# Two gated cross-attention layers, each followed by top-two mixture-of-experts blocks

A Trainium2 kernel in raw Bass, and a series of changes to it. Each change is traced through the code, then its result is given.

The kernel runs a software pipeline over STEPS, from -1 to NB + 3, with KT = 12 slots kt in each step, so that keys, scores, attention, experts and the final update of X belong to different batches in one step. PE writes its results into PSUM tensors such as pKV, pST, pMX, pO, pFH and pFY; the scalar engine evacuates keys and values and computes exponentials, the vector engine evacuates pFH and pFY and takes maxima, and gpsimd forms low-order parts, normalisation and the sums of expert products. pFY and pFH are each shared by many short uses: the tables fy_uses and fh_uses list them by step and kt, PE raises fy_ready or fh_ready for each, the evacuation raises fy_free or fh_free, and upto turns a use into the count to wait for. Expert products go to ysc, the weighted sums to acc, and the end of an odd step adds them into one slot of X and raises x_done. All order between engines comes from counted semaphore waits.

## The inputs

The reference program's inputs, by name, type and shape:

~~~text
x: float32 [16, 56, 128]
ctx_1024: float32 [16, 1500, 128]
mask_BxSxS2_ik1: int32 [16, 56, 1500]
g_xattn: float32 [2]
g_ffn: float32 [2]
L0_xattn_Wq: float32 [128, 128]
L0_xattn_bq: float32 [128]
L0_xattn_Wk: float32 [128, 128]
L0_xattn_bk: float32 [128]
L0_xattn_Wv: float32 [128, 128]
L0_xattn_bv: float32 [128]
L0_xattn_Wo: float32 [128, 128]
L0_xattn_bo: float32 [128]
L0_ffn_gate_w: float32 [128, 8]
L0_ffn_w1: float32 [8, 128, 512]
L0_ffn_b1: float32 [8, 512]
L0_ffn_w2: float32 [8, 512, 128]
L0_ffn_b2: float32 [8, 128]
L1_xattn_wq_kernel: float32 [128, 128]
L1_xattn_wq_bias: float32 [128]
L1_xattn_wk_kernel: float32 [128, 128]
L1_xattn_wk_bias: float32 [128]
L1_xattn_wv_kernel: float32 [128, 128]
L1_xattn_wv_bias: float32 [128]
L1_xattn_wo_kernel: float32 [128, 128]
L1_xattn_wo_bias: float32 [128]
L1_ffn_gate_W: float32 [128, 8]
L1_ffn_W1: float32 [8, 128, 64]
L1_ffn_b1: float32 [8, 64]
L1_ffn_W2: float32 [8, 64, 128]
L1_ffn_b2: float32 [8, 128]
L1_ffn_Ws1: float32 [128, 64]
L1_ffn_bs1: float32 [64]
L1_ffn_Ws2: float32 [64, 128]
L1_ffn_bs2: float32 [128]
L1_ffn_route_scale: float32 []
~~~

## The kernel

This version passes the check below. Parts that the changes do not touch are left out, as marked.

~~~python
from contextlib import ExitStack
import concourse.bass as bass
from concourse import mybir
ALU = mybir.AluOpType
ACT = mybir.ActivationFunctionType
AX = mybir.AxisListType
F32 = mybir.dt.float32
F16 = mybir.dt.float16
I32 = mybir.dt.int32
LAYERS = 2
B, S, D, S2 = 16, 56, 128, 1500
H = 16
HD = D // H
PAIRS = H // 2
PR = 2 * HD
G = B // 2
T = 2 * S
NB = LAYERS * B
KT, KP = 12, 125
CH, CW = 3, 500
KPC = CW // KP
KW = 128
VW = PR + 2
MASK0 = 3 * PR
SHIFT0 = MASK0 + S
ROWS = SHIFT0 + 2
SHIFT0_L0 = 3 * PR
ROWS_L0 = SHIFT0_L0 + 2
HALF = 64
HP = PAIRS // 2
SHW = CW // 2
RING = 4
NMAX = CH * PAIRS
MAXES_PER_KT = NMAX // KT
E_LAG = 3
AV_LAG = E_LAG + 2
QK_SCALE = 4.0
EXP_SCALE = 1.0 / (QK_SCALE * QK_SCALE * float(HD) ** 0.5)
BIG = 32768.0
EPS = 1e-5
E0, F0C = 8, 4
E1, F1 = 8, 64
NE = 8
COLS = {}
# ... lines 45 to 50 left out
NCOLS = _at
BO, GX, GF, RS, NBC = 0, 2 * D, 2 * D + 2, 2 * D + 4, 2 * D + 5
def has_k(s):
    return -1 <= s <= NB - 2
def has_v(s):
    return 0 <= s <= NB - 1
def has_m(s):
    return 0 <= s <= NB - 1
def has_q(s):
    return s % 2 == 1 and -1 <= s <= NB - 3
def has_a(s):
    return s % 2 == 1 and 3 <= s <= NB + 1
def has_f(s):
    return s % 2 == 0 and 4 <= s <= NB + 2
def has_end(s):
    return s % 2 == 1 and 5 <= s <= NB + 3
def has_mask(s):
    return s == 4 or s % 2 == 0 and B <= s <= NB - 4
def sums_last(s):
    return s == NB + 1
def ends(s):
    return s == NB + 3
def is_batch(n):
    return 0 <= n < NB
def layer_of(n):
    return n // B
def tile_at(kt, lag):
    return (1, kt - lag) if kt >= lag else (2, kt - lag + KT)
def kv_uses(s):
    uses = []
# ... lines 81 to 84 left out
        uses += [(first, "v0", 1), (first + 1, "v1", 1), (10, "v2", 1)]
    return uses
def fh_uses(s):
    uses = []
    if has_q(s):
        uses += [(2, "qT", 2), (3, "q", 2)] if s < 0 else [(4, "qT", 2), (6, "q", 2)]
    if has_a(s):
        uses += [(10, "h0", 1), (11, "h1", 1)]
    if has_f(s) and layer_of(s - 3) == 0:
        uses += [(e - 2, f"h{e}", 1) for e in range(2, 8)]
    return uses
def fy_uses(s):
    uses = []
    if has_m(s - 1):
        uses.append((0, "ct", 1))
    if has_end(s) and not sums_last(s):
        uses += [(1, "y2", 0), (2, "y3", 1), (4, "yb", 1)]
    if is_batch(s - 2):
        uses.append((5, "sum", 1))
    if sums_last(s):
        uses += [(5, "y0", 0), (5, "y1", 1), (6, "yb", 1)]
    if has_a(s):
        uses += [(7, "y", 1)] + [(7, "y2", 0), (7, "y3", 1)] * sums_last(s) + [(9, "xT", 1), (10, "lg", 1)]
    if has_f(s):
        uses.append((7, "gT", 1))
    if has_f(s) and not sums_last(s + 1):
        uses += [(10, "y0", 0), (10, "y1", 1)]
    return sorted(uses, key=lambda u: u[0])
def issued_before(uses, s, kt):
    if kt > 0:
        return [(0, u[1]) for u in uses(s) if u[0] == kt - 1]
    return [(1, u[1]) for u in uses(s - 1) if u[0] == KT - 1]
# ... lines 117 to 127 left out
def before(uses, s, freed=False):
    return sum(u[2] if freed else 1 for t in range(-1, s) for u in uses(t))
def upto(uses, s, name, freed=False):
    n = before(uses, s, freed)
    for u in uses(s):
        n += u[2] if freed else 1
        if u[1] == name:
            return n
    raise KeyError((s, name))
# ... lines 137 to 151 left out
def pool_links(s):
    n = 0
    if has_q(s):
        n += 3
    if is_batch(s - 2):
        n += 1
    if has_a(s):
        n += 2
    if has_end(s) and not ends(s):
        n += 3
    return n
def opens_layer(n):
    return n in (B, B + 1)
def b_total(n, c):
    return sum(96 if layer_of(t) == 0 else 80 if opens_layer(t) and c == CH - 1 else 64 for t in range(n + 1))
def q_total(n):
    return sum(96 if layer_of(t) == 0 else 64 if opens_layer(t) else 48 for t in range(n + 1))
def qexp_total(n):
    return sum(32 if layer_of(t) == 0 else 16 for t in range(n % 2, n + 1, 2))
# ... lines 171 to 173 left out
    def at(self, f):
        return f(self.s)
STEPS = range(-1, NB + 4)
# ... lines 177 to 179 left out
def build(nc, x, ctxT, mask, wpack, bqrow, bcast, wo, bvc, w1_0, w2_0, b2_0, w1_1, w2_1, b2_1, ws2, bs1, out):
    with ExitStack() as ctx:
        def sb(name, shape, dt=F32):
            return ctx.enter_context(nc.sbuf_tensor(name, shape, dt))
        def ps(name, shape):
            return ctx.enter_context(nc.psum_tensor(name, shape, F32))
        def sem(name):
            return ctx.enter_context(nc.semaphore(name))
        W = sb("W", [128, NCOLS])
# ... lines 189 to 211 left out
        X = sb("X", [T, G * D])
        C = sb("C", [128, S2])
# ... lines 214 to 223 left out
        V = sb("V", [128, 2, KT, PAIRS, VW])
        P = sb("P", [128, RING, PAIRS * T])
# ... lines 226 to 248 left out
        OM = sb("OM", [128, 2, T])
        rden = sb("rden", [128, T])
        ON = sb("ON", [128, 2, 2, S])
        XF = sb("XF", [T, D])
# ... lines 253 to 265 left out
        HR = sb("HR", [128, E0 * F0C, T])
# ... lines 267 to 319 left out
        def apart(eng):
            eng.sem_inc(passed, 1)
# ... lines 322 to 326 left out
        def xg(g):
            return X[:, D * (g % G):D * (g % G + 1)]
# ... lines 329 to 342 left out
        def _(sp):
# ... lines 344 to 460 left out
            run_steps(step)
            sp.wait_ge(x_done, 2 * G - 1)
            sp.dma_start(out[0:(G - 1) * T, :].rearrange("(g t) d -> t g d", g=G - 1),
                         X[:, 0:(G - 1) * D].rearrange("t (g d) -> t g d", g=G - 1)).then_inc(stored, 16)
            sp.wait_ge(x_done, 2 * G)
            sp.dma_start(out[(G - 1) * T:, :], X[:, (G - 1) * D:]).then_inc(stored, 16)
            sp.wait_ge(stored, 32)
        @block.gpsimd
        def _(pool):
# ... lines 470 to 491 left out
            def low_part(st, c):
                if not has_k(st.s):
                    return
                cols = slice(c * CW, (c + 1) * CW)
                pool.wait_ge(kv_free, st.at(lambda s: upto(kv_uses, s, f"k{c}", True)))
                apart(pool)
                if st.s >= 0:
                    pool.wait_ge(kop_in[c], b_total(st.s, c))
                    apart(pool)
                nc.gpsimd.tensor_copy(khi[:, cols], kfull[:, c, :]).then_inc(khi_done, 1)
                pool.wait_ge(khi_done, st.at(lambda s: CH * (s + 1) + c + 1))
                nc.gpsimd.tensor_tensor(klo[:, cols], kfull[:, c, :], khi[:, cols], ALU.subtract).then_inc(klo_done, 1)
            def expert_low(st, i):
                if st.s in (2, 3):
                    e = 4 * (st.s - 2) + i
                    pool.wait_ge(w1_hi, e + 1)
                    apart(pool)
                    nc.gpsimd.tensor_tensor(w1lo[:, e, :], w1raw[:, raw_columns(e)], w1hi[:, e, :], ALU.subtract
                                            ).then_inc(w1_split, 1)
            def mask_part(st, c):
                if has_q(st.s) and st.s + 1 >= B:
                    cols = slice(c * CW, (c + 1) * CW)
                    pool.wait_ge(kop_in[c], b_total(st.s, c))
                    apart(pool)
                    nc.gpsimd.tensor_copy(maskop[:, cols], maskraw[:, cols]).then_inc(maskop_done, 1)
            def step(st):
                s = st.s
                linked = [0]
                def link(ins):
                    linked[0] += 1
                    ins.then_inc(pool_link, 1)
                    pool.wait_ge(pool_link, links_before(s) + linked[0])
                if has_q(s):
                    pool.wait_ge(statq_done, q_count(s) + 1)
                    apart(pool)
                    link(nc.gpsimd.tensor_scalar(veq[:, :], mvq[:, 1:2], EPS, None, ALU.add))
                    link(nc.gpsimd.tensor_tensor(rsq[:, :], veq[:, :], mhalf[:, :], ALU.pow))
                    if s + 1 >= B:
                        pool.wait_ge(keep_done, mask_count(s) + 1)
                        apart(pool)
                    link(nc.gpsimd.tensor_tensor(rkq[:, :], rsq[:, :], keep[:, :], ALU.mult))
                    if s >= 1:
                        pool.wait_ge(fh_ready, upto(fh_uses, s - 2, "qT"))
                        apart(pool)
                    nc.gpsimd.tensor_scalar(xnq[:, :], xg((s + 1) // 2), mvq[:, 0:1], rkq[:, :],
                                            ALU.subtract, ALU.mult).then_inc(xnq_done, 1)
                low_part(st, 0)
                expert_low(st, 0)
                mask_part(st, 0)
                low_part(st, 1)
                expert_low(st, 1)
                mask_part(st, 1)
                if is_batch(s - 2):
                    l = layer_of(s - 2)
                    pool.wait_ge(fy_free, upto(fy_uses, s, "sum", True))
                    apart(pool)
                    if s >= 4:
                        pool.wait_ge(fy_ready, upto(fy_uses, s - 2 + (s + 1) % 2, "y"))
                        apart(pool)
                    link(nc.gpsimd.tensor_tensor(OM[:, s % 2, :], OM[:, s % 2, :], rden[:, :], ALU.mult))
                    nc.gpsimd.tensor_tensor(ON[:, :, s % 2, :], OM[:, s % 2, :].rearrange("p (r q) -> p r q", r=2),
                                            bvE[:, l, :].unsqueeze(2).broadcast_to([128, 2, S]),
                                            ALU.add).then_inc(on_done, 1)
                mask_part(st, 2)
                low_part(st, 2)
                expert_low(st, 2)
                expert_low(st, 3)
                if has_a(s):
# ... lines 560 to 563 left out
                    if s >= 5:
                        pool.wait_ge(fy_ready, upto(fy_uses, s - 2, "xT"))
                        apart(pool)
                    nc.gpsimd.tensor_scalar(xnf[:, :], XF[:, :], mvf[:, 0:1], rsf[:, :],
                                            ALU.subtract, ALU.mult).then_inc(xnf_done, 1)
                if has_end(s) and not ends(s):
                    pool.wait_ge(fy_free, upto(fy_uses, s if sums_last(s) else s - 1, "y1", True))
                    apart(pool)
                    y0, y1 = ysc[:, 0, 0:2, :], ysc[:, 1, 0:2, :]
                    link(nc.gpsimd.tensor_tensor(y0, y0, ysc[:, 0, 2:4, :], ALU.add))
                    pool.wait_ge(fy_free, upto(fy_uses, s, "y3", True))
                    apart(pool)
                    link(nc.gpsimd.tensor_tensor(y1, y1, ysc[:, 1, 2:4, :], ALU.add))
                    link(nc.gpsimd.tensor_tensor(y0, y0, y1, ALU.add))
                    nc.gpsimd.tensor_tensor(acc[:, 1, :], ysc[:, 0, 0, :], ysc[:, 0, 1, :], ALU.add).then_inc(ysum_done, 1)
                if has_mask(s):
                    pool.wait_ge(mask_in, 16 * (maskraw_count(s) + 1))
                    apart(pool)
                    nc.gpsimd.tensor_scalar(maskraw[:, :], maskin[:, :], 0, -BIG, ALU.is_equal, ALU.mult
                                            ).then_inc(mask_done, 1)
                assert linked[0] == pool_links(s), (s, linked[0], pool_links(s))
                if s <= NB - 3:
                    for c in range(CH):
                        cols = slice(c * CW, (c + 1) * CW)
                        if c == 0:
                            pool.wait_ge(c_in, st.at(lambda s: 16 * (s + 2)))
                            apart(pool)
                        if s >= 0:
                            pool.wait_ge(kv_ready, st.at(lambda s: upto(kv_uses, s, f"v{c}")))
                            apart(pool)
                        nc.gpsimd.tensor_copy(Chi[:, s % 2, cols], C[:, cols]).then_inc(chi_done, 1)
# ... lines 595 to 599 left out
        def _(act):
# ... lines 601 to 604 left out
            for h in range(2):
                act.dma_start(bq_row[:, HALF * h:HALF * (h + 1)].rearrange("o (r p) -> o r p", r=PR),
                              bqrow[:, 0:D].rearrange("o (r h p) -> h o r p", r=PR, h=2)[h]).then_inc(bias_in, 16)
            act.dma_start(bq_row[:, D:], bqrow[:, D:]).then_inc(bias_in, 16)
            for c in range(CH):
                cols = slice(c * CW, (c + 1) * CW)
                act.wait_ge(c0_in[c], 16)
                nc.scalar.activation(Chi[:, 0, cols], C[:, cols], ACT.Copy).then_inc(init_chi, 1)
                if c == 0:
                    act.wait_ge(init_k, 2)
                    nc.scalar.activation(w("wk0").rearrange("d (h r p) -> d h r p", r=PR, h=2),
                                         w("wq0").rearrange("d (r h p) -> d h r p", r=PR, h=2), ACT.Copy).then_inc(init_q, 1)
            def early_loads(s, kt):
                if s == -1 and kt == 5:
                    act.wait_ge(fh_free, upto(fh_uses, s, "q", True))
                    queries(act, 0)
                if s == 0 and kt == 0:
                    act.wait_ge(init_p, 2)
                    for b in range(2):
                        for h in range(2):
# ... lines 625 to 628 left out
                if s == -1 and kt == 8:
                    act.wait_ge(init_w, 4)
                    for g in range(4):
                        rows = slice(32 * g, 32 * g + PR)
                        act.dma_start(woE[rows, :, :, :], wo.rearrange("l (r g i) n -> g i l r n", r=2, g=4)[g]
                                      ).then_inc(wo_in, 16)
                        act.dma_start(bvE[rows, :, :], bvc.rearrange("l g i r -> g i l r")[g]).then_inc(wo_in, 16)
                if s == 0 and kt == 11:
                    act.wait_ge(bc_in, 16)
                    nc.scalar.activation(gains[:, :], bc[:, GX:GX + 4], ACT.Tanh).then_inc(init_a, 1)
            def exps(st, kt, h):
                back, tile = tile_at(kt, E_LAG)
                if not is_batch(st.s - back):
                    return
                slot = tile % RING
                act.wait_ge(st_ready, st.at(lambda s: 2 * (KT * (s - back) + tile) + h + 1))
                if h == 0 and (st.s > back or tile >= RING):
                    act.wait_ge(av_done, st.at(lambda s: KT * (s - back) + tile - RING + 1))
                nc.scalar.activation(P[0:KP, slot, h * 4 * T:(h + 1) * 4 * T], pST[0:KP, h, 0:4 * T], ACT.Exp,
                                     scale=EXP_SCALE).then_inc(exp_done, 1)
            def gelus(s):
                act.wait_ge(fh_free, before(fh_uses, s + 1, True))
                if layer_of(s - 3) == 0:
                    for part in range(4):
                        two = HR[:, 2 * F0C * part:2 * F0C * (part + 1), :]
                        nc.scalar.activation(two, two, ACT.Gelu).then_inc(gelu_done, 1)
                else:
                    nc.scalar.activation(HR[:, 0:4, :], HR[:, 0:4, :], ACT.Gelu).then_inc(gelu_done, 1)
                    nc.scalar.activation(HR[0:F1, 4, :], HR[0:F1, 4, :], ACT.Gelu).then_inc(gelu_done, 1)
            def step(st):
                s = st.s
                def evacuate(kt):
                    for use in [u[1] for u in kv_uses(s) if u[0] == kt]:
                        c = int(use[1])
                        act.wait_ge(kv_ready, st.at(lambda s: upto(kv_uses, s, use)))
                        if use[0] == "k":
                            if s >= 0:
                                act.wait_ge(klo_done, st.at(lambda s: CH * s + c + 1))
                            else:
                                act.wait_ge(init_b, 1)
                            nc.scalar.activation(kfull[:, c, :], pKV[:, 0:CW], ACT.Identity,
                                                 bias=bkp[:, 0:1] if s + 1 < B else w("bk1"), scale=1.0).then_inc(kv_free, 1)
                        else:
                            if s >= 2:
                                act.wait_ge(av_done, st.at(lambda s: KT * (s - 1)))
                            nc.scalar.activation(
                                V[0:KP, s % 2, 4 * c:4 * c + 4, :, 0:PR].rearrange("k t p i -> k (t p) i"),
                                pKV[0:KP, :].rearrange("k (m i) -> k m i", i=PR), ACT.Copy).then_inc(kv_free, 1)
                for kt in range(KT):
                    side_by_side = has_m(s) and layer_of(s) == 0
                    if has_f(s) and kt == 10:
                        evacuate(kt)
                    early_loads(s, kt)
                    exps(st, kt, 0)
                    if not side_by_side and not (has_f(s) and kt == 10):
                        evacuate(kt)
                    exps(st, kt, 1)
                    if side_by_side and not (has_f(s) and kt == 10):
                        evacuate(kt)
                    if s in (2, 3) and kt in (1, 3, 5, 7):
                        e = 4 * (s - 2) + kt // 2
                        act.wait_ge(w1_in[e], 16)
                        nc.scalar.activation(w1hi[:, e, :], w1raw[:, raw_columns(e)], ACT.Copy).then_inc(w1_hi, 1)
                    if kt == 0 and has_q(s) and s + 1 >= B:
                        act.wait_ge(mask_done, st.at(lambda s: mask_count(s) + 1))
                        nc.scalar.activation(masksink, maskraw[:, :], ACT.Copy, accum_out=masksum[:, :]
                                             ).then_inc(masksum_done, 1)
                    if kt == 11 and has_a(s):
                        act.wait_ge(logit_done, st.at(lambda s: a_count(s) + 1))
                        if layer_of(s - 2) == 0:
                            nc.scalar.activation(ge[:, :], lg[:, :], ACT.Exp, bias=lneg[:, :], scale=1.0
# ... lines 700 to 708 left out
        def _(dve):
# ... lines 710 to 742 left out
            def key_bias():
                dve.wait_ge(bias_in, 16 * 5)
                nc.vector.tensor_scalar(bkp[:, :], bkp[:, :], QK_SCALE, None, ALU.mult).then_inc(init_b, 1)
            def other_weights():
                dve.wait_ge(w_in, 16)
# ... lines 748 to 753 left out
            def masks():
                dve.wait_ge(init_p, 13)
                nc.vector.memset(gate[:, NE:NE + 1], 1.0).then_inc(init_l, 1)
                ig = ident[:, :].rearrange("p (g i) -> p g i", g=4)
                for k, (a, b) in enumerate(((0, HD), (HD, PR), (PR, PR + 1), (PR + 1, VW))):
# ... lines 759 to 771 left out
            def step(st):
                s = st.s
                linked = [0]
                def link(ins, alone=False):
                    linked[0] += 1
                    k = linked[0]
                    ins.then_inc(dve_link, 1)
                    dve.wait_ge(dve_link, st.at(lambda s: links_before(s) + k))
                    if alone:
                        apart(dve)
# ... lines 782 to 785 left out
                def hidden(back, use):
                    e, t = int(use[1]), s - back
                    ready(fh_ready, fh_uses, back, use)
                    if layer_of(t - 2 if has_a(t) else t - 3) == 0:
                        nc.vector.tensor_tensor(
                            HR[:, F0C * e:F0C * (e + 1), :], pFH[:, 0:F0C * T].rearrange("p (c t) -> p c t", c=F0C),
                            w("b1_0")[:, F0C * e:F0C * (e + 1)].unsqueeze(2).broadcast_to([128, F0C, T]),
                            ALU.add).then_inc(fh_free, 1)
                    elif e == 0:
                        nc.vector.tensor_tensor(
                            HR[:, 0:4, :], pFH[:, 0:4 * T].rearrange("p (c t) -> p c t", c=4),
                            w("b1_1").unsqueeze(2).broadcast_to([128, 4, T]), ALU.add).then_inc(fh_free, 1)
                    else:
                        nc.vector.tensor_scalar(HR[0:F1, 4, :], pFH[0:F1, 0:T], bs1b[:, 0:1], None, ALU.add
# ... lines 800 to 821 left out
                def from_fy(back, use):
                    ready(fy_ready, fy_uses, back, use)
                    l = layer_of(s - back - 2)
                    if use == "ct":
                        if s > 1:
                            dve.wait_ge(shift_in, 32 * (s - 1))
                        nc.vector.tensor_copy(ct[:, :], pFY[0:2 * PAIRS, 0:T // 2].bitcast(F16)).then_inc(fy_free, 1)
                    elif use == "sum":
                        if s > 2:
                            dve.wait_ge(on_done, st.at(lambda s: s - 2))
                        nc.vector.reciprocal(rden[:, :], pFY[:, 0:T]).then_inc(fy_free, 1)
                    elif use == "y":
                        if s >= 5:
                            dve.wait_ge(xnf_done, a_count(s))
                            dve.wait_ge(fy_ready, upto(fy_uses, s - 2, "xT"))
                        nc.vector.scalar_tensor_tensor(out=xnf[:, :], in0=pFY[0:T, 0:D], scalar=gains[0:T, l:l + 1],
                                                       in1=xg((s - back - 3) // 2), op0=ALU.mult, op1=ALU.add
                                                       ).then_inc(fy_free, 1)
                        freed(fy_free, fy_uses, back, use)
                        link(nc.vector.tensor_tensor(XF[:, :], xnf[:, :], tbo[:, l, :], ALU.add))
                        link(nc.vector.bn_stats(stf[:, :], XF[:, :]), alone=True)
                        nc.vector.bn_aggr(mvf[:, :], stf[:, :]).then_inc(statf_done, 1)
                    elif use == "xT":
                        if l == 0:
                            link(nc.vector.tensor_copy(xnfT[:, :], pFY[:, 0:T]))
                            link(nc.vector.tensor_copy(xfhi[:, :], pFY[:, 0:T]))
                            nc.vector.tensor_tensor(xflo[:, :], pFY[:, 0:T], xfhi[:, :], ALU.subtract).then_inc(fy_free, 1)
                        else:
                            nc.vector.tensor_copy(xnfT[:, :], pFY[:, 0:T]).then_inc(fy_free, 1)
                    elif use == "lg":
                        nc.vector.tensor_copy(lg[:, :], pFY[0:T, 0:NE]).then_inc(fy_free, 1)
                        freed(fy_free, fy_uses, back, use)
                        if l == 0:
                            link(nc.vector.tensor_reduce(lmax[:, :], lg[:, :], AX.X, ALU.max))
                        nc.vector.tensor_scalar(lneg[:, :], lmax[:, :] if l == 0 else lg[:, 0:1], -1.0, None,
                                                ALU.mult).then_inc(logit_done, 1)
                    elif use == "gT":
                        nc.vector.tensor_copy(gateT[:, :], pFY[0:NE + 1, 0:T]).then_inc(fy_free, 1)
                    elif use == "yb":
                        l = layer_of(s - 4)
                        nc.vector.scalar_tensor_tensor(out=acc[:, 0, :], in0=pFY[0:T, 0:D], scalar=gains[0:T, 2 + l:3 + l],
                                                       in1=XF[:, :], op0=ALU.mult, op1=ALU.add).then_inc(fy_free, 1)
                    elif use in ("y1", "y3"):
                        k = int(use[1]) // 2
                        nc.vector.tensor_tensor(ysc[:, k, :, :], pFY[0:T, 0:4 * D].rearrange("t (e d) -> t e d", e=4),
                                                gate[:, 4 * k:4 * k + 4].unsqueeze(2).broadcast_to([T, 4, D]),
                                                ALU.mult).then_inc(fy_free, 1)
                def shares(kt):
                    p = ge if layer_of(s - 3) == 0 else gp
                    if kt == 1:
                        dve.wait_ge(gexp_done, a_count(s))
                        if layer_of(s - 3) == 1:
                            link(nc.vector.tensor_scalar(g1[:, :], ge[:, :], 1.0, None, ALU.add))
                            link(nc.vector.reciprocal(g2[:, :], g1[:, :]))
                            link(nc.vector.tensor_scalar(gp[:, :], g2[:, :], bc[0:T, RS:RS + 1], None, ALU.mult))
                    if kt == 2:
                        link(nc.vector.max(out=top[:, :], in_=p[:, :]))
                    if kt == 3:
                        link(nc.vector.memset(top[:, 2:8], -1.0e30))
                        link(nc.vector.match_replace(out=rest[:, :], in_to_replace=top[:, :], in_values=p[:, :], imm_value=0.0))
                    if kt == 4:
                        link(nc.vector.tensor_tensor(gden[:, :], top[:, 0:1], top[:, 1:2], ALU.add))
                        link(nc.vector.tensor_tensor(gsp[:, :], p[:, :], rest[:, :], ALU.subtract))
                    if kt == 5:
                        link(nc.vector.reciprocal(grd[:, :], gden[:, :]))
                        nc.vector.tensor_scalar(gate[:, 0:NE], gsp[:, :], grd[:, :], None, ALU.mult).then_inc(gate_done, 1)
                def largest(m):
                    c, i = divmod(m, PAIRS)
                    p = HP * (1 - m % 2) + i // 2 if layer_of(s) == 0 else i
                    nc.vector.tensor_reduce(mx[:, s % 2, c, p:p + 1], pMX[0:T, m % 2, 0:CW], AX.X, ALU.max
                                            ).then_inc(max_done, 1)
                if s == 3:
                    dve.wait_ge(f_in, 16 * 4)
                for kt in range(KT):
# ... lines 896 to 899 left out
                    if kt == 0 and has_m(s - 1):
                        dve.wait_ge(max_done, st.at(lambda s: NMAX * s))
                        link(nc.vector.tensor_reduce(m8[:, :], mx[:, (s - 1) % 2, :, :].rearrange("t c p -> t p c"), AX.X, ALU.max))
                        if s > 1:
                            dve.wait_ge(fy_ready, st.at(lambda s: upto(fy_uses, s - 1, "ct")))
                        mh = m8[:, :].rearrange("t (h p) -> t h p", h=2)
                        link(nc.vector.tensor_scalar(cc[:, :, 0, :], mh, 1.0 / BIG, None, ALU.mult))
                        nc.vector.scalar_tensor_tensor(out=cc[:, :, 1, :], in0=cc[:, :, 0, :], scalar=-BIG, in1=mh,
                                                       op0=ALU.mult, op1=ALU.add).then_inc(cc_ready, 1)
                    for back, use in issued_before(fy_uses, s, kt):
                        from_fy(back, use)
                    for back, use in issued_before(fh_uses, s, kt):
                        from_fh(back, use)
                    if kt == AV_LAG and is_batch(s - 2):
                        dve.wait_ge(av_done, st.at(lambda s: KT * (s - 1)))
                        if s >= 4:
                            dve.wait_ge(on_done, st.at(lambda s: s - 3))
                        of = pO[:, 0:2 * T].rearrange("p (r j q) -> p j r q", r=2, j=2)
                        om = OM[:, s % 2, :].rearrange("p (r q) -> p r q", r=2)
                        link(nc.vector.tensor_scalar(om, of[:, 0], headmask[:, 0:1], None, ALU.mult))
                        nc.vector.scalar_tensor_tensor(out=om, in0=of[:, 1], scalar=headmask[:, 1:2], in1=om,
                                                       op0=ALU.mult, op1=ALU.add).then_inc(o_free, 1)
                    if has_m(s):
                        m = MAXES_PER_KT * kt
                        dve.wait_ge(mx_ready, st.at(lambda s: NMAX * s + m + 1))
                        largest(m)
                    if has_m(s):
                        m = MAXES_PER_KT * kt + 1
                        dve.wait_ge(mx_ready, st.at(lambda s: NMAX * s + m + 1))
                        largest(m)
                    if has_f(s):
                        shares(kt)
                    if ends(s) and kt == 3:
                        y0, y1 = ysc[:, 0, 0:2, :], ysc[:, 1, 0:2, :]
                        link(nc.vector.tensor_tensor(y0, y0, ysc[:, 0, 2:4, :], ALU.add))
                        link(nc.vector.tensor_tensor(y1, y1, ysc[:, 1, 2:4, :], ALU.add))
                        link(nc.vector.tensor_tensor(y0, y0, y1, ALU.add))
                        link(nc.vector.tensor_tensor(acc[:, 1, :], ysc[:, 0, 0, :], ysc[:, 0, 1, :], ALU.add))
                    if has_end(s) and kt == 11:
                        if not ends(s):
                            dve.wait_ge(ysum_done, end_count(s) + 1)
                        dve.wait_ge(fy_free, upto(fy_uses, s, "yb", True))
                        g = 2 + layer_of(s - 4)
                        nc.vector.scalar_tensor_tensor(out=xg((s - 5) // 2), in0=acc[:, 1, :],
                                                       scalar=gains[0:T, g:g + 1], in1=acc[:, 0, :],
                                                       op0=ALU.mult, op1=ALU.add).then_inc(x_done, 1)
                    if has_q(s) and kt == 1:
                        if s + 1 >= B:
                            dve.wait_ge(x_done, st.at(lambda s: (s + 1 - B) // 2 + 1))
                        if s >= 1:
                            dve.wait_ge(xnq_done, q_count(s))
# ... lines 951 to 972 left out
        def _(pe):
# ... lines 974 to 982 left out
            def score_half(st, kt, h):
                back, tile = tile_at(kt, E_LAG)
                n = st.s - back
                if not is_batch(n):
                    return
                if h == 0:
                    score_operands(n, tile)
                b, keys = n % 2, keys_of(tile)
                if n > 0 or tile > 0:
                    pe.wait_ge(exp_done, 2 * (KT * n + tile) + h - 1)
                for i in range(HP):
                    if layer_of(n) == 0:
                        rows, slot = slice(HALF * h, HALF * h + ROWS_L0), i
                    else:
                        rows, slot = slice(0, ROWS), HP * h + i
                    mm = nc.tensor.matmul(pST[0:keys.stop - keys.start, h, i * T:(i + 1) * T],
                                          kop[rows, b, slot, keys],
                                          qexp[rows, b, slot, :, :].rearrange("r j q -> r (j q)"),
                                          start=True, stop=True)
                mm.then_inc(st_ready, 1)
            def weigh(st, kt):
# ... lines 1004 to 1007 left out
                if last == 1:
                    pe.wait_ge(kv_free, st.at(lambda s: upto(kv_uses, s - back, "v2", True)))
                    if st.s > back:
                        pe.wait_ge(o_free, st.at(lambda s: s - back))
# ... lines 1012 to 1021 left out
            def max_scores(st, m):
                n, b = st.s, st.s % 2
                c, i = divmod(m, PAIRS)
                if m == 0:
                    pe.wait_ge(qmax_in, q_total(n))
                if i == 0:
                    pe.wait_ge(kop_in[c], b_total(n, c))
                if n > 0 or m > 1:
                    pe.wait_ge(max_done, NMAX * n + m - 1)
                if layer_of(n) == 0:
                    h = 1 - m % 2
                    rows, slot = slice(HALF * h, HALF * h + SHIFT0_L0), i // 2
                else:
                    rows, slot = slice(0, SHIFT0), i
                nc.tensor.matmul(pMX[0:T, m % 2, 0:CW], qmax[rows, b, slot, :, :].rearrange("r j q -> r (j q)"),
                                 kop[rows, b, slot, c * CW:(c + 1) * CW], start=True, stop=True).then_inc(mx_ready, 1)
            def step(st):
# ... lines 1039 to 1054 left out
                def project(kt):
                    for use in [u[1] for u in kv_uses(s) if u[0] == kt]:
                        c = int(use[1])
                        free(kv_free, kv_uses, use)
                        if use[0] == "k":
                            if s == -1:
                                pe.wait_ge(init_k, 2)
                                pe.wait_ge(init_clo, c + 1)
                            else:
                                pe.wait_ge(ctx_split, st.at(lambda s: CH * s + c + 1))
                            b, l, cols = (s + 1) % 2, layer_of(s + 1), slice(c * CW, (c + 1) * CW)
                            for i, (m, x_) in enumerate(((Whi, Chi), (Whi, Clo), (Wlo, Chi))):
                                mm = nc.tensor.matmul(pKV[:, 0:CW], m[:, l, 0, :], x_[:, b, cols],
                                                      start=(i == 0), stop=(i == 2))
                        else:
                            l = layer_of(s)
                            for i in range(KPC):
                                first = (KPC * c + i) * KP
                                rows = min(KW, S2 - first)
                                cols = slice(first, first + rows)
                                for k, (x_, m) in enumerate(((Chi, Whi), (Chi, Wlo), (Clo, Whi))):
                                    mm = nc.tensor.matmul(pKV[0:rows, i * D:(i + 1) * D], x_[:, s % 2, cols], m[:, l, 1, :],
                                                          start=(k == 0), stop=(k == 2))
                        mm.then_inc(kv_ready, 1)
                def early(use):
                    return use in ("y0", "y1") and not sums_last(s)
                def small(use):
                    free(fy_free, fy_uses, use)
                    if use == "sum":
                        pe.wait_ge(o_free, st.at(lambda s: s - 1))
                        mm = nc.tensor.matmul(pFY[:, 0:T], sel[:, :], OM[:, s % 2, :], start=True, stop=True)
                    elif use == "y":
                        pe.wait_ge(on_done, st.at(lambda s: s - 1))
                        l = layer_of(s - 2)
                        for r in range(2):
                            mm = nc.tensor.matmul(pFY[0:T, 0:D], ON[:, r, :, :].rearrange("p b q -> p (b q)"), woE[:, l, r, :],
                                                  start=(r == 0), stop=(r == 1))
                    elif use == "xT":
                        pe.wait_ge(xnf_done, st.at(lambda s: a_count(s) + 1))
                        mm = nc.tensor.transpose(pFY[:, 0:T], xnf[:, :], ident[0:T, 0:T])
                    elif use == "lg":
                        mm = nc.tensor.matmul(pFY[0:T, 0:NE], xnfT[:, :], w(f"gate{layer_of(s - 2)}"),
                                              start=True, stop=True)
                    elif use == "gT":
                        pe.wait_ge(gate_done, st.at(lambda s: f_count(s) + 1))
                        mm = nc.tensor.transpose(pFY[0:NE + 1, 0:T], gate[:, :], ident[0:T, 0:T])
                    elif use == "ct":
                        pe.wait_ge(cc_ready, st.at(lambda s: s))
                        mm = nc.tensor.transpose(pFY[0:2 * PAIRS, 0:T // 2].bitcast(F16),
                                                 cc[:, :, :, :].rearrange("t h i p -> t (h i p)"), ident16[0:T, 0:T])
                    elif use == "yb":
                        l = layer_of(s - 4)
                        if l == 1:
                            nc.tensor.matmul(pFY[0:T, 0:D], HR[0:F1, 4, :], ws2b[:, :], start=True, stop=False)
                        mm = nc.tensor.matmul(pFY[0:T, 0:D], gateT[:, :], b2x[:, l, :], start=(l == 0), stop=True)
                    else:
                        if s == 4 or s == 5:
                            pe.wait_ge(w2_in[int(use[1])], 32)
                        if use == "y0" or use == "y1" and layer_of(s - 3) == 0:
                            pe.wait_ge(gelu_done, gelu_count(s) + (0 if sums_last(s) else 1 + int(use[1])))
                        if use == "y2":
                            pe.wait_ge(gelu_done, gelu_count(s))
                        l = layer_of(s - 4 if s % 2 else s - 3)
                        i = int(use[1])
                        if l == 1 and i % 2:
                            pe.wait_ge(fy_ready, upto(fy_uses, s, f"y{i - 1}"))
                        for e in experts_of(l, i):
                            o = pFY[0:T, columns_of(e)]
                            if l == 0:
                                for c in range(F0C):
                                    mm = nc.tensor.matmul(o, HR[:, F0C * e + c, :], w2a[:, e, c, :],
                                                          start=(c == 0), stop=(c == F0C - 1))
                            else:
                                half = slice(F1 * (e % 2), F1 * (e % 2 + 1))
                                mm = nc.tensor.matmul(o, HR[half, e // 2, :], w2b[half, e // 2, :],
                                                      start=True, stop=True)
                    mm.then_inc(fy_ready, 1)
                for kt in range(KT):
                    m0 = MAXES_PER_KT * kt
# ... lines 1134 to 1143 left out
                            max_scores(st, m0 + 1)
                        small("y0")
                        small("y1")
                        score_half(st, kt, 0)
                        score_half(st, kt, 1)
                    elif together:
                        for h in range(2):
                            max_scores(st, m0 + h)
                            score_half(st, kt, h)
                        weigh(st, kt)
                        project(kt)
                    else:
                        if apart_ and not late:
                            max_scores(st, m0)
                        weigh(st, kt)
                        score_half(st, kt, 0)
                        if apart_ and late:
                            max_scores(st, m0)
                        project(kt)
                        if apart_:
                            max_scores(st, m0 + 1)
                        score_half(st, kt, 1)
                    for use in [u[1] for u in fy_uses(s) if u[0] == kt and not early(u[1])]:
                        small(use)
                    for use in [u[1] for u in fh_uses(s) if u[0] == kt]:
                        free(fh_free, fh_uses, use)
                        if use == "qT":
                            pe.wait_ge(xnq_done, st.at(lambda s: q_count(s) + 1))
                            nc.tensor.transpose(pFH[:, 0:T], xnq[:, :], ident[0:T, 0:T])
                            nc.tensor.transpose(pFH[0:1, 128:128 + T], keep[:, :], ident[0:T, 0:T]).then_inc(fh_ready, 1)
                        elif use == "q":
                            l = layer_of(s + 1)
# ... lines 1176 to 1182 left out
                            nc.tensor.matmul(pFH[:, 0:T], bq, keepT[:, :],
                                             start=False, stop=True).then_inc(fh_ready, 1)
                        else:
                            e = int(use[1:])
# ... lines 1187 to 1204 left out
def kernel(**inputs):
# ... lines 1206 to 1239 left out
    for name, a in arrays.items():
        a = np.ascontiguousarray(a)
        given[f"in_{name}"] = a
        args.append(nc.dram_tensor(f"in_{name}", a.shape, mybir.dt.from_np(a.dtype), kind="ExternalInput").ap())
    args.append(nc.dram_tensor("out_0", (B * S, D), F32, kind="ExternalOutput").ap())
# ... lines 1245 to 1248 left out
~~~

## The check

Each version is built for the chip and then run in the instruction-level simulator with its race detector on. The run must end, and the outputs must be finite and agree with the reference within bounds. A version can fail by a data race (a PSUM bank conflict among them), a semaphore race, a deadlock, NaN or inf, wrong values, a read of memory that it has not written, or a refusal by the build. The simulator fills memory that was never written with NaN and refuses most reads of bytes that still belong to an earlier tile.

## Change 1, to the kernel above

~~~diff
--- before.py
+++ after.py
@@ -930,14 +930,13 @@
                     if has_f(s):
                         shares(kt)
                     if ends(s) and kt == 3:
+                        dve.wait_ge(x_done, end_count(s))
                         y0, y1 = ysc[:, 0, 0:2, :], ysc[:, 1, 0:2, :]
                         link(nc.vector.tensor_tensor(y0, y0, ysc[:, 0, 2:4, :], ALU.add))
                         link(nc.vector.tensor_tensor(y1, y1, ysc[:, 1, 2:4, :], ALU.add))
                         link(nc.vector.tensor_tensor(y0, y0, y1, ALU.add))
                         link(nc.vector.tensor_tensor(acc[:, 1, :], ysc[:, 0, 0, :], ysc[:, 0, 1, :], ALU.add))
-                    if has_end(s) and kt == 11:
-                        if not ends(s):
-                            dve.wait_ge(ysum_done, end_count(s) + 1)
+                    if ends(s) and kt == 11:
                         dve.wait_ge(fy_free, upto(fy_uses, s, "yb", True))
                         g = 2 + layer_of(s - 4)
                         nc.vector.scalar_tensor_tensor(out=xg((s - 5) // 2), in0=acc[:, 1, :],
~~~

The vector engine's final update of xg is limited to the last step, and that step's sums now begin with a wait on x_done. Two things are to be checked: whether x_done and X still receive one update for every step with has_end, and whether acc[:, 1, :] is rewritten in the last step only after its earlier readers have finished.

has_end holds in 16 odd steps, 5 to 35. The update of xg and its `.then_inc(x_done, 1)` now sit under `if ends(s) and kt == 11:`, true in step 35 alone, so steps 5 to 33 leave X unchanged and x_done at 0.

From step 15 the vector engine, at kt 1 of a has_q step, executes `dve.wait_ge(x_done, st.at(lambda s: (s + 1 - B) // 2 + 1))`; for s = 15 that is 0 + 1 = 1. The single raise belongs to step 35, on the same engine, behind this wait. The Trainium skill's page "PSUM — Partial Sum Buffer" states that the VectorE queue is strict FIFO, so the vector engine waits for itself. PE then stops on max_done in max_scores, and gpsimd stops on statq_done.

For acc[:, 1, :], gpsimd still writes it in steps 5 to 33, now without a reader. The new wait in step 35 asks for end_count(35) = 15 ahead of the only raise, a second wait of the engine on itself. Step 15 comes first, so the run deadlocks there.

Verdict: it deadlocks.

Result: the version deadlocked.

~~~text
DeadlockException: Deadlock detected!
simulate(): machine quiescent with 7 timeline(s) still parked — deadlock:
  Core 0: DVE waits for an instruction of its own.
  Core 0: DVE is stuck at I-7936 (EventSemaphore, just before kernel.py:954): x_done (Sem179) is 0 and must be >= 1. DVE I-9766 (TensorScalarPtr, kernel.py:942) would add 1, but comes 1013 instructions after this wait, on the same engine.
  Core 0: ACT is stuck at I-4959 (EventSemaphore, just before kernel.py:647): st_ready (Sem159) is 336 and must be >= 337. PE I-15887 (Matmult, kernel.py:997) would add 1, but comes 5 instructions after I-15880, where PE is stuck; 431 more instructions would add to it.
[cut]
~~~

## Change 2, to the kernel above

~~~diff
--- before.py
+++ after.py
@@ -91,7 +91,7 @@
     if has_a(s):
         uses += [(10, "h0", 1), (11, "h1", 1)]
     if has_f(s) and layer_of(s - 3) == 0:
-        uses += [(e - 2, f"h{e}", 1) for e in range(2, 8)]
+        uses += [(k, f"h{e}", 1) for e, k in zip(range(2, 8), (0, 1, 2, 3, 6, 7))]
     return uses
 def fy_uses(s):
     uses = []
@@ -158,7 +158,7 @@
     if has_a(s):
         n += 2
     if has_end(s) and not ends(s):
-        n += 3
+        n += 4
     return n
 def opens_layer(n):
     return n in (B, B + 1)
@@ -576,6 +576,13 @@
                     link(nc.gpsimd.tensor_tensor(y1, y1, ysc[:, 1, 2:4, :], ALU.add))
                     link(nc.gpsimd.tensor_tensor(y0, y0, y1, ALU.add))
                     nc.gpsimd.tensor_tensor(acc[:, 1, :], ysc[:, 0, 0, :], ysc[:, 0, 1, :], ALU.add).then_inc(ysum_done, 1)
+                    pool.wait_ge(ysum_done, end_count(s) + 1)
+                    apart(pool)
+                    g = 2 + layer_of(s - 4)
+                    link(nc.gpsimd.tensor_scalar(acc[:, 1, :], acc[:, 1, :], gains[0:T, g:g + 1], None, ALU.mult))
+                    pool.wait_ge(fy_free, upto(fy_uses, s, "yb", True))
+                    apart(pool)
+                    nc.gpsimd.tensor_tensor(xg((s - 5) // 2), acc[:, 1, :], acc[:, 0, :], ALU.add).then_inc(x_done, 1)
                 if has_mask(s):
                     pool.wait_ge(mask_in, 16 * (maskraw_count(s) + 1))
                     apart(pool)
@@ -859,10 +866,14 @@
                         nc.vector.tensor_copy(gateT[:, :], pFY[0:NE + 1, 0:T]).then_inc(fy_free, 1)
                     elif use == "yb":
                         l = layer_of(s - 4)
+                        if s >= 7:
+                            dve.wait_ge(x_done, end_count(s))
                         nc.vector.scalar_tensor_tensor(out=acc[:, 0, :], in0=pFY[0:T, 0:D], scalar=gains[0:T, 2 + l:3 + l],
                                                        in1=XF[:, :], op0=ALU.mult, op1=ALU.add).then_inc(fy_free, 1)
                     elif use in ("y1", "y3"):
                         k = int(use[1]) // 2
+                        if k == 0 and end_count(s - back):
+                            dve.wait_ge(ysum_done, end_count(s - back))
                         nc.vector.tensor_tensor(ysc[:, k, :, :], pFY[0:T, 0:4 * D].rearrange("t (e d) -> t e d", e=4),
                                                 gate[:, 4 * k:4 * k + 4].unsqueeze(2).broadcast_to([T, 4, D]),
                                                 ALU.mult).then_inc(fy_free, 1)
@@ -907,7 +918,8 @@
                         nc.vector.scalar_tensor_tensor(out=cc[:, :, 1, :], in0=cc[:, :, 0, :], scalar=-BIG, in1=mh,
                                                        op0=ALU.mult, op1=ALU.add).then_inc(cc_ready, 1)
                     for back, use in issued_before(fy_uses, s, kt):
-                        from_fy(back, use)
+                        if use != "ct":
+                            from_fy(back, use)
                     for back, use in issued_before(fh_uses, s, kt):
                         from_fh(back, use)
                     if kt == AV_LAG and is_batch(s - 2):
@@ -923,6 +935,8 @@
                         m = MAXES_PER_KT * kt
                         dve.wait_ge(mx_ready, st.at(lambda s: NMAX * s + m + 1))
                         largest(m)
+                    if kt == 1 and has_m(s - 1):
+                        from_fy(0, "ct")
                     if has_m(s):
                         m = MAXES_PER_KT * kt + 1
                         dve.wait_ge(mx_ready, st.at(lambda s: NMAX * s + m + 1))
@@ -930,14 +944,13 @@
                     if has_f(s):
                         shares(kt)
                     if ends(s) and kt == 3:
+                        dve.wait_ge(x_done, end_count(s))
                         y0, y1 = ysc[:, 0, 0:2, :], ysc[:, 1, 0:2, :]
                         link(nc.vector.tensor_tensor(y0, y0, ysc[:, 0, 2:4, :], ALU.add))
                         link(nc.vector.tensor_tensor(y1, y1, ysc[:, 1, 2:4, :], ALU.add))
                         link(nc.vector.tensor_tensor(y0, y0, y1, ALU.add))
                         link(nc.vector.tensor_tensor(acc[:, 1, :], ysc[:, 0, 0, :], ysc[:, 0, 1, :], ALU.add))
-                    if has_end(s) and kt == 11:
-                        if not ends(s):
-                            dve.wait_ge(ysum_done, end_count(s) + 1)
+                    if ends(s) and kt == 11:
                         dve.wait_ge(fy_free, upto(fy_uses, s, "yb", True))
                         g = 2 + layer_of(s - 4)
                         nc.vector.scalar_tensor_tensor(out=xg((s - 5) // 2), in0=acc[:, 1, :],
@@ -1150,6 +1163,8 @@
                         for h in range(2):
                             max_scores(st, m0 + h)
                             score_half(st, kt, h)
+                            if kt == 1 and h == 0 and has_m(s - 1):
+                                small("ct")
                         weigh(st, kt)
                         project(kt)
                     else:
@@ -1159,11 +1174,13 @@
                         score_half(st, kt, 0)
                         if apart_ and late:
                             max_scores(st, m0)
+                        if kt == 1 and has_m(s - 1):
+                            small("ct")
                         project(kt)
                         if apart_:
                             max_scores(st, m0 + 1)
                         score_half(st, kt, 1)
-                    for use in [u[1] for u in fy_uses(s) if u[0] == kt and not early(u[1])]:
+                    for use in [u[1] for u in fy_uses(s) if u[0] == kt and u[1] != "ct" and not early(u[1])]:
                         small(use)
                     for use in [u[1] for u in fh_uses(s) if u[0] == kt]:
                         free(fh_free, fh_uses, use)
~~~

The final update of xg moves to gpsimd except in the last step, "ct" is issued and evacuated inside kt 1, and the hidden experts' slots are respaced. Two things are to be checked: whether small("ct") and from_fy(0, "ct") keep the order that fy_uses counts, and whether x_done and ysum_done order every reuse of acc and ysc across gpsimd and vector.

At kt 1 PE calls small("ct") after max_scores with m = 2 and before m = 3 in both printed branches that take it, and the kt 0 loop skips "ct". The vector engine calls from_fy(0, "ct") between largest(2) and largest(3). max_scores with m = 3 needs NMAX * n + 2 maxima, which largest(1) completes, so neither engine holds the other. No other entry has kt 0, and "y2" follows at kt 1: "ct" stays first in each step's counts.

In steps 5 to 33 gpsimd writes acc[:, 1, :], awaits its own ysum_done, scales through link, awaits "yb" in fy_free, then adds into xg and raises x_done: 15 raises. From step 7 the "yb" write of acc[:, 0, :] awaits x_done at end_count(s), the previous add. Step 35 rewrites acc[:, 1, :] after x_done 15 and makes the sixteenth raise. "y1" awaits ysum_done at end_count(s - back), in step 6 the sum of step 5, whose linked adds read both halves of ysc. "y3" follows "y1" on the vector queue.

Verdict: it passes the check.

Result: the version passed the check.

## Change 3, on top of change 2

~~~diff
--- before.py
+++ after.py
@@ -68,6 +68,8 @@
     return s == 4 or s % 2 == 0 and B <= s <= NB - 4
 def sums_last(s):
     return s == NB + 1
+def plain(s):
+    return s < NB
 def ends(s):
     return s == NB + 3
 def is_batch(n):
@@ -96,7 +98,7 @@
 def fy_uses(s):
     uses = []
     if has_m(s - 1):
-        uses.append((0, "ct", 1))
+        uses.append((1, "ct", 1))
     if has_end(s) and not sums_last(s):
         uses += [(1, "y2", 0), (2, "y3", 1), (4, "yb", 1)]
     if is_batch(s - 2):
@@ -158,7 +160,7 @@
     if has_a(s):
         n += 2
     if has_end(s) and not ends(s):
-        n += 4
+        n += 4 + plain(s) + plain(s - 1)
     return n
 def opens_layer(n):
     return n in (B, B + 1)
@@ -521,6 +523,13 @@
                     linked[0] += 1
                     ins.then_inc(pool_link, 1)
                     pool.wait_ge(pool_link, links_before(s) + linked[0])
+                def weight_products(k):
+                    if has_end(s) and not ends(s) and plain(s if k else s - 1):
+                        pool.wait_ge(fy_free, upto(fy_uses, s if k else s - 1, f"y{2 * k + 1}", True))
+                        apart(pool)
+                        part = ysc[:, k, :, :]
+                        link(nc.gpsimd.tensor_tensor(part, part, gate[:, 4 * k:4 * k + 4].unsqueeze(2).broadcast_to([T, 4, D]),
+                                                     ALU.mult))
                 if has_q(s):
                     pool.wait_ge(statq_done, q_count(s) + 1)
                     apart(pool)
@@ -537,9 +546,11 @@
                                             ALU.subtract, ALU.mult).then_inc(xnq_done, 1)
                 low_part(st, 0)
                 expert_low(st, 0)
+                weight_products(0)
                 mask_part(st, 0)
                 low_part(st, 1)
                 expert_low(st, 1)
+                weight_products(1)
                 mask_part(st, 1)
                 if is_batch(s - 2):
                     l = layer_of(s - 2)
@@ -653,6 +664,13 @@
                     act.wait_ge(av_done, st.at(lambda s: KT * (s - back) + tile - RING + 1))
                 nc.scalar.activation(P[0:KP, slot, h * 4 * T:(h + 1) * 4 * T], pST[0:KP, h, 0:4 * T], ACT.Exp,
                                      scale=EXP_SCALE).then_inc(exp_done, 1)
+            def products_out(s, use):
+                k = int(use[1]) // 2
+                act.wait_ge(fy_ready, upto(fy_uses, s, use))
+                if use == "y1" and s >= 6:
+                    act.wait_ge(ysum_done, end_count(s))
+                nc.scalar.activation(ysc[:, k, :, :], pFY[0:T, 0:4 * D].rearrange("t (e d) -> t e d", e=4), ACT.Copy
+                                     ).then_inc(fy_free, 1)
             def gelus(s):
                 act.wait_ge(fh_free, before(fh_uses, s + 1, True))
                 if layer_of(s - 3) == 0:
@@ -686,6 +704,10 @@
                     if has_f(s) and kt == 10:
                         evacuate(kt)
                     early_loads(s, kt)
+                    if kt == 11 and has_f(s) and plain(s):
+                        products_out(s, "y1")
+                    if kt == 3 and has_end(s) and plain(s):
+                        products_out(s, "y3")
                     exps(st, kt, 0)
                     if not side_by_side and not (has_f(s) and kt == 10):
                         evacuate(kt)
@@ -870,6 +892,8 @@
                             dve.wait_ge(x_done, end_count(s))
                         nc.vector.scalar_tensor_tensor(out=acc[:, 0, :], in0=pFY[0:T, 0:D], scalar=gains[0:T, 2 + l:3 + l],
                                                        in1=XF[:, :], op0=ALU.mult, op1=ALU.add).then_inc(fy_free, 1)
+                    elif use in ("y1", "y3") and plain(s - back):
+                        pass
                     elif use in ("y1", "y3"):
                         k = int(use[1]) // 2
                         if k == 0 and end_count(s - back):
~~~

In plain steps the scalar engine copies the expert products into ysc and gpsimd multiplies them by gate; "ct" is listed at kt 1. Two things are to be checked: whether the vector engine rewrites gate only after both weight_products calls have read it, and whether products_out overwrites ysc only after gpsimd has summed the previous pair.

shares rewrites gate[:, 0:NE] at kt 5 of each even has_f step. Both weight_products calls run in gpsimd's odd step s through link, whose wait on pool_link lets nothing follow until they finish. Later in step s gpsimd raises xnf_done. PE's "xT" awaits `xnf_done` at a_count(s) + 1, and the vector engine evacuates "xT" at kt 10 of step s after its fy_ready. The next rewrite comes at kt 5 of step s + 1, so both reads of gate precede it.

The scalar engine fills ysc[:, 0] at kt 11 of even step s and ysc[:, 1] at kt 3 of step s + 1. From step 6, "y1" awaits ysum_done at end_count(s): 1 in step 6, 13 in step 30. That raise belongs to the last of gpsimd's adds over ysc in step s - 1; the linked adds before it read both halves. "y3" follows "y1" on the scalar queue. In step 33 the vector engine awaits 14 itself. The vector branch for plain steps is `pass`, so each "y1" and "y3" raises fy_free once, and pool_links counts 4 plus the two new links.

Verdict: it passes the check.

Result: the version passed the check.

## Change 4, on top of change 3

~~~diff
--- before.py
+++ after.py
@@ -160,7 +160,7 @@
     if has_a(s):
         n += 2
     if has_end(s) and not ends(s):
-        n += 4 + plain(s) + plain(s - 1)
+        n += 3 + plain(s) + plain(s - 1)
     return n
 def opens_layer(n):
     return n in (B, B + 1)
@@ -587,13 +587,6 @@
                     link(nc.gpsimd.tensor_tensor(y1, y1, ysc[:, 1, 2:4, :], ALU.add))
                     link(nc.gpsimd.tensor_tensor(y0, y0, y1, ALU.add))
                     nc.gpsimd.tensor_tensor(acc[:, 1, :], ysc[:, 0, 0, :], ysc[:, 0, 1, :], ALU.add).then_inc(ysum_done, 1)
-                    pool.wait_ge(ysum_done, end_count(s) + 1)
-                    apart(pool)
-                    g = 2 + layer_of(s - 4)
-                    link(nc.gpsimd.tensor_scalar(acc[:, 1, :], acc[:, 1, :], gains[0:T, g:g + 1], None, ALU.mult))
-                    pool.wait_ge(fy_free, upto(fy_uses, s, "yb", True))
-                    apart(pool)
-                    nc.gpsimd.tensor_tensor(xg((s - 5) // 2), acc[:, 1, :], acc[:, 0, :], ALU.add).then_inc(x_done, 1)
                 if has_mask(s):
                     pool.wait_ge(mask_in, 16 * (maskraw_count(s) + 1))
                     apart(pool)
@@ -888,16 +881,12 @@
                         nc.vector.tensor_copy(gateT[:, :], pFY[0:NE + 1, 0:T]).then_inc(fy_free, 1)
                     elif use == "yb":
                         l = layer_of(s - 4)
-                        if s >= 7:
-                            dve.wait_ge(x_done, end_count(s))
                         nc.vector.scalar_tensor_tensor(out=acc[:, 0, :], in0=pFY[0:T, 0:D], scalar=gains[0:T, 2 + l:3 + l],
                                                        in1=XF[:, :], op0=ALU.mult, op1=ALU.add).then_inc(fy_free, 1)
                     elif use in ("y1", "y3") and plain(s - back):
                         pass
                     elif use in ("y1", "y3"):
                         k = int(use[1]) // 2
-                        if k == 0 and end_count(s - back):
-                            dve.wait_ge(ysum_done, end_count(s - back))
                         nc.vector.tensor_tensor(ysc[:, k, :, :], pFY[0:T, 0:4 * D].rearrange("t (e d) -> t e d", e=4),
                                                 gate[:, 4 * k:4 * k + 4].unsqueeze(2).broadcast_to([T, 4, D]),
                                                 ALU.mult).then_inc(fy_free, 1)
@@ -968,13 +957,14 @@
                     if has_f(s):
                         shares(kt)
                     if ends(s) and kt == 3:
-                        dve.wait_ge(x_done, end_count(s))
                         y0, y1 = ysc[:, 0, 0:2, :], ysc[:, 1, 0:2, :]
                         link(nc.vector.tensor_tensor(y0, y0, ysc[:, 0, 2:4, :], ALU.add))
                         link(nc.vector.tensor_tensor(y1, y1, ysc[:, 1, 2:4, :], ALU.add))
                         link(nc.vector.tensor_tensor(y0, y0, y1, ALU.add))
                         link(nc.vector.tensor_tensor(acc[:, 1, :], ysc[:, 0, 0, :], ysc[:, 0, 1, :], ALU.add))
-                    if ends(s) and kt == 11:
+                    if has_end(s) and kt == 11:
+                        if not ends(s):
+                            dve.wait_ge(ysum_done, end_count(s) + 1)
                         dve.wait_ge(fy_free, upto(fy_uses, s, "yb", True))
                         g = 2 + layer_of(s - 4)
                         nc.vector.scalar_tensor_tensor(out=xg((s - 5) // 2), in0=acc[:, 1, :],
~~~

The final update of xg returns from gpsimd to the vector engine, and the waits on x_done and ysum_done ahead of writes to acc and ysc are removed. Two things are to be checked: whether gpsimd rewrites acc[:, 1, :] only after the vector engine has read it, and whether vector writes to ysc outside plain steps follow gpsimd's last reads.

The vector engine reads acc[:, 1, :] at kt 11 of step s, after ysum_done reaches end_count(s) + 1. gpsimd rewrites it in step s + 2, behind a fy_free wait that counts through "y1" of step s + 1, or of step 33 itself. "gT" of step s + 1 lies inside that count, and the vector engine frees it at kt 8, behind its earlier read. "y1" comes after "gT" on PE too, and "gT" awaits gate_done, raised by the vector engine at kt 5 of step s + 1. The Trainium skill's page "PSUM — Partial Sum Buffer" gives the VectorE queue as strict FIFO, so the read is over. acc[:, 0, :] is now written and read by the vector engine alone.

Outside plain steps the vector engine writes ysc for "y1" and "y3" of step 33, "y1" of step 34 and "y3" of step 35. At kt 11 of step 31 it awaited ysum_done 13 + 1 = 14, gpsimd's last reads before step 33. At kt 11 of step 33 it awaited 15, which covers steps 34 and 35. products_out keeps its own ysum_done wait.

Verdict: it passes the check.

Result: the version passed the check.

## Change 5, to the kernel above

~~~diff
--- before.py
+++ after.py
@@ -923,6 +923,8 @@
                         m = MAXES_PER_KT * kt
                         dve.wait_ge(mx_ready, st.at(lambda s: NMAX * s + m + 1))
                         largest(m)
+                    if kt == 1 and has_m(s - 1):
+                        from_fy(0, "ct")
                     if has_m(s):
                         m = MAXES_PER_KT * kt + 1
                         dve.wait_ge(mx_ready, st.at(lambda s: NMAX * s + m + 1))
@@ -930,6 +932,7 @@
                     if has_f(s):
                         shares(kt)
                     if ends(s) and kt == 3:
+                        dve.wait_ge(x_done, end_count(s))
                         y0, y1 = ysc[:, 0, 0:2, :], ysc[:, 1, 0:2, :]
                         link(nc.vector.tensor_tensor(y0, y0, ysc[:, 0, 2:4, :], ALU.add))
                         link(nc.vector.tensor_tensor(y1, y1, ysc[:, 1, 2:4, :], ALU.add))
~~~

A call of from_fy(0, "ct") is added at kt 1 while the loop over issued_before stays as it was, and the last step's sums first wait on x_done. Two things are to be checked: whether x_done has reached end_count(s) independently of the instructions behind that wait, and whether fy_free rises exactly as often as fy_uses counts for "ct".

The vector engine raises x_done at kt 11 of each has_end step, and 15 such steps, 5 to 33, precede step 35. `dve.wait_ge(x_done, end_count(s))` asks for 15 there. All those raises stand ahead on the same queue, so the wait is met.

At kt 1 of step 1, issued_before(fy_uses, 1, 1) returns "ct" with back 0, and the loop copies pFY into ct. After largest(2) the added line calls from_fy(0, "ct") again. The shift_in wait needs s > 1, and fy_ready 1 was reached before the first copy. The mx_ready wait between them rests on max_scores with m = 2, which awaited max_done 25: largest(0), issued ahead of the first copy. No wait before the second write of ct covers the first, which is a data race by the detector's rule.

On a chip the second copy stores the same bytes. The harm there is the count: "ct" gives four raises by step 2, so gpsimd's wait for 3 passes before "sum" has filled rden. That comes a step later than the unordered write.

Verdict: it fails with a data race.

Result: the version failed with a data race.

~~~text
RaceCondition: Single-core race (core 0)
WRITE(ct) without proper synchronization with prior op WRITE(ct) which is DVE instruction #71, but this WRITE is only synchronized with DVE instructions through #69.
Prior Instruction I-6525 : DVE TensorCopy wait:S[fy_ready]>=1 out=[dt.float16@ct_set:[[112, 16], [1, 112]]] in=[dt.float16@pFY_set:[[1024, 16], [1, 112]]]  update:S[fy_free]++1
Current Instruction I-6529 : DVE TensorCopy wait:S[fy_ready]>=1 out=[dt.float16@ct_set:[[112, 16], [1, 112]]] in=[dt.float16@pFY_set:[[1024, 16], [1, 112]]]  update:S[fy_free]++1
~~~

## Change 6, on top of change 2

~~~diff
--- before.py
+++ after.py
@@ -96,7 +96,7 @@
 def fy_uses(s):
     uses = []
     if has_m(s - 1):
-        uses.append((0, "ct", 1))
+        uses.append((1, "ct", 1))
     if has_end(s) and not sums_last(s):
         uses += [(1, "y2", 0), (2, "y3", 1), (4, "yb", 1)]
     if is_batch(s - 2):
@@ -866,8 +866,6 @@
                         nc.vector.tensor_copy(gateT[:, :], pFY[0:NE + 1, 0:T]).then_inc(fy_free, 1)
                     elif use == "yb":
                         l = layer_of(s - 4)
-                        if s >= 7:
-                            dve.wait_ge(x_done, end_count(s))
                         nc.vector.scalar_tensor_tensor(out=acc[:, 0, :], in0=pFY[0:T, 0:D], scalar=gains[0:T, 2 + l:3 + l],
                                                        in1=XF[:, :], op0=ALU.mult, op1=ALU.add).then_inc(fy_free, 1)
                     elif use in ("y1", "y3"):
~~~

The "ct" entry of fy_uses moves to kt 1, and the vector engine's wait on x_done before the "yb" write of acc[:, 0, :] is removed. Two things are to be checked: whether some other semaphore chain orders gpsimd's read of acc[:, 0, :] before that write in every step, and whether the "ct" entry still precedes "y2" in the counts of fy_ready and fy_free.

In step s gpsimd adds acc[:, 1, :] and acc[:, 0, :] into xg; the next "yb" write of acc[:, 0, :] falls in step s + 2. Behind that add, up to step 29, gpsimd copies `Chi[:, s % 2, cols]`. PE's "k" matmuls of step s + 1 read the same half of Chi, since b is (s + 2) % 2 there, after waiting on ctx_split. PE is then past the copy and so past the add, and "yb" of step s + 2 is later on PE, with the vector engine awaiting its fy_ready. This orders the writes of steps 7 to 31. In step 33 "sum" at kt 6 awaits on_done 31, raised in gpsimd's step 32, before "yb" at kt 7. In step 35 the x_done wait for 15 at kt 3 precedes "yb" at kt 5.

fy_uses appends "ct" before "y2", and sorted by kt alone keeps that order at kt 1. PE issues small("ct") inside kt 1, ahead of the loop that issues "y2". The vector engine calls from_fy(0, "ct") at kt 1 and skips the entry at kt 2. No entry has kt 0, so every upto value stands.

Verdict: it passes the check.

Result: the version passed the check.

## Change 7, on top of change 2

~~~diff
--- before.py
+++ after.py
@@ -91,12 +91,12 @@
     if has_a(s):
         uses += [(10, "h0", 1), (11, "h1", 1)]
     if has_f(s) and layer_of(s - 3) == 0:
-        uses += [(k, f"h{e}", 1) for e, k in zip(range(2, 8), (0, 1, 2, 3, 6, 7))]
+        uses += [(e - 2, f"h{e}", 1) for e in range(2, 8)]
     return uses
 def fy_uses(s):
     uses = []
     if has_m(s - 1):
-        uses.append((0, "ct", 1))
+        uses.append((1, "ct", 1))
     if has_end(s) and not sums_last(s):
         uses += [(1, "y2", 0), (2, "y3", 1), (4, "yb", 1)]
     if is_batch(s - 2):
~~~

The hidden experts h2 to h7 return to slots kt 0 to 5, and the "ct" entry of fy_uses moves to kt 1. Two things are to be checked: whether small("ct") and from_fy(0, "ct") each still run once at the place fy_uses counts, and whether the fh_ready and fh_free waits for h2 to h7 can all be met in the new slots.

fy_uses appends "ct" before "y2", and the sort by kt keeps it first at kt 1. PE issues small("ct") inside kt 1, and the loop over kt 1 entries drops it with `u[1] != "ct"`. The vector engine calls from_fy(0, "ct") at kt 1; at kt 2 issued_before lists the entry and `if use != "ct":` drops it. That gives one fy_ready and one fy_free per step, first as counted, with no kt 0 entry to overtake.

In even steps 4 to 18 fh_uses holds only h2 to h7, at kt 0 to 5. PE issues h{e} at the end of kt e - 2, and the vector engine evacuates it near the top of kt e - 1, before that slot's maxima. At kt 1 the vector order is h2, largest(2), "ct", largest(3). PE's order is h2 at the end of kt 0, then m = 2, "ct", m = 3, h3. When PE needs pFH back for h3, the vector engine has nothing before h2's evacuation that PE still holds. The same spacing carries to h7, issued at kt 5 and freed at kt 6, four slots before "y0" at kt 10.

Verdict: it passes the check.

Result: the version passed the check.

## Change 8, on top of change 3

~~~diff
--- before.py
+++ after.py
@@ -974,7 +974,9 @@
                         link(nc.vector.tensor_tensor(y1, y1, ysc[:, 1, 2:4, :], ALU.add))
                         link(nc.vector.tensor_tensor(y0, y0, y1, ALU.add))
                         link(nc.vector.tensor_tensor(acc[:, 1, :], ysc[:, 0, 0, :], ysc[:, 0, 1, :], ALU.add))
-                    if ends(s) and kt == 11:
+                    if has_end(s) and kt == 11:
+                        if not ends(s):
+                            dve.wait_ge(ysum_done, end_count(s) + 1)
                         dve.wait_ge(fy_free, upto(fy_uses, s, "yb", True))
                         g = 2 + layer_of(s - 4)
                         nc.vector.scalar_tensor_tensor(out=xg((s - 5) // 2), in0=acc[:, 1, :],
@@ -1187,8 +1189,6 @@
                         for h in range(2):
                             max_scores(st, m0 + h)
                             score_half(st, kt, h)
-                            if kt == 1 and h == 0 and has_m(s - 1):
-                                small("ct")
                         weigh(st, kt)
                         project(kt)
                     else:
~~~

The vector engine's final update of xg runs again in every step with has_end, beside gpsimd's, and the together branch no longer issues small("ct"). Two things are to be checked: whether X and x_done are updated exactly once per such step, and whether every step with has_m(s - 1) still issues the transpose that from_fy(0, "ct") awaits on fy_ready.

gpsimd adds into xg and raises x_done in steps 5 to 33. With `if has_end(s) and kt == 11:` the vector engine does both again, from an acc[:, 1, :] that gpsimd also scales by gains. X gets two updates and x_done two raises in each of 15 steps. This is a fault, but its first step is 5.

In step 1 the vector engine calls from_fy(0, "ct") at kt 1, after largest(2). No earlier step has an fy_uses entry, so it awaits fy_ready 1. Step 1 has has_m and lies in layer 0, the scalar engine's side_by_side case, and goes through `elif together:`, where small("ct") is gone, while the later loop still drops "ct" with `u[1] != "ct"`. "ct" is the only entry of step 1, so fy_ready stays 0 there.

PE runs on: m = 3 needs max_done 26, m = 4 needs 27, m = 5 at kt 2 needs 28. The vector engine has completed 24 + 3 = 27 maxima; the next, largest(3), stands behind its "ct" wait. PE's next raise of fy_ready lies in step 2, behind m = 5. Each waits for the other, and the kernel deadlocks in step 1.

Verdict: it deadlocks.

Result: the version deadlocked.

~~~text
DeadlockException: Deadlock detected!
simulate(): machine quiescent with 9 timeline(s) still parked — deadlock:
  Core 0: DVE waits for PE, PE waits for DVE.
  Core 0: DVE is stuck at I-6813 (TensorCopy, kernel.py:857): fy_ready (Sem165) is 0 and must be >= 1. PE I-10647 (Matmult, kernel.py:1124) would add 1, but comes 316 instructions after I-10234, where PE is stuck; 192 more instructions would add to it.
  Core 0: PE is stuck at I-10234 (Matmult, kernel.py:1075): max_done (Sem157) is 27 and must be >= 28. DVE I-6815 (TensorReduce, kernel.py:926) would add 1, but comes 1 instruction after I-6813, where DVE is stuck; 740 more instructions would add to it.
[cut]
~~~
